# Raw Bass NCA step (conv, GELU MLP, 3x3 local attention): setup PSUM banks, DMA semaphores and loop peeling reworked

A Trainium2 kernel in raw Bass, reviewed for correctness before it was run.

## The reference

~~~python
import numpy as np
import jax
import jax.numpy as jnp
def _softmax(x, axis=-1):
    return jax.nn.softmax(x, axis=axis)
def _gelu(x):
    return jax.nn.gelu(x, approximate=True)
def _silu(x):
    return jax.nn.silu(x)
def _sigmoid(x):
    return jax.nn.sigmoid(x)
def _layernorm(x, axis=-1, eps=1e-05):
    m = jnp.mean(x, axis=axis, keepdims=True)
    v = jnp.var(x, axis=axis, keepdims=True)
    return (x - m) / jnp.sqrt(v + eps)
def _scatter_add(tgt, idx, src, axis=0):
    return tgt.at[idx].add(src)
def _segment_sum(src, seg, n):
    return jax.ops.segment_sum(src, seg, n)
kernel_name = 'mk_conv_seq_d1_conv_nhwc256_r2_3cfb64'
def setup_inputs(seed: int=0):
    np.random.seed(seed)
    _w = jnp.asarray
    def _rec_inputs():
        import jax
        import jax.numpy as jnp
        _gk = jax.random.key(seed)
        x = -0.0003929 + 0.9999 * jax.random.normal(jax.random.fold_in(_gk, 1), (16, 32, 32, 128), jnp.float32)
        return x
    x = _rec_inputs()
    def _L0_conv_setup():
        import math
        import jax, jax.numpy as jnp
        import numpy as np
        B, H, W, C = (16, 32, 32, 128)
        _POS = [(-1, -1), (-1, 0), (-1, 1), (0, -1), (0, 0), (0, 1), (1, -1), (1, 0), (1, 1)]
        def _local_attn(hn, w_qkv, b_qkv):
            Bb, Hh, Ww, Cc = hn.shape
            qkv = jnp.einsum('bhwc,dc->bhwd', hn, w_qkv) + b_qkv
            q, k, v = jnp.split(qkv, 3, axis=-1)
            kp = jnp.pad(k, ((0, 0), (1, 1), (1, 1), (0, 0)))
            vp = jnp.pad(v, ((0, 0), (1, 1), (1, 1), (0, 0)))
            scale = 1.0 / math.sqrt(Cc)
            scores = jnp.stack([(q * kp[:, 1 + dy:1 + dy + Hh, 1 + dx:1 + dx + Ww, :]).sum(-1) for dy, dx in _POS], axis=-1) * scale
            w = jax.nn.softmax(scores, axis=-1)
            out = jnp.zeros_like(v)
            for i, (dy, dx) in enumerate(_POS):
                out = out + w[..., i:i + 1] * vp[:, 1 + dy:1 + dy + Hh, 1 + dx:1 + dx + Ww, :]
            return out
        key = jax.random.key(seed)
        ks = jax.random.split(key, 6)
        return {'h': jax.random.normal(ks[0], (B, H, W, C), jnp.float32), 'w_perc': jax.random.normal(ks[1], (3 * C, 1, 3, 3), jnp.float32) * 0.1, 'b_perc': jnp.zeros((3 * C,), jnp.float32), 'w_up1': jax.random.normal(ks[2], (2 * C, 3 * C, 1, 1), jnp.float32) * 0.02, 'b_up1': jnp.zeros((2 * C,), jnp.float32), 'w_up2': jax.random.normal(ks[3], (C, 2 * C, 1, 1), jnp.float32) * 0.02, 'b_up2': jnp.zeros((C,), jnp.float32), 'w_qkv': jax.random.normal(ks[4], (3 * C, C), jnp.float32) * 0.02, 'b_qkv': jnp.zeros((3 * C,), jnp.float32)}
    _L0_conv_all = _L0_conv_setup()
    _L0_conv_in = {k: v for k, v in _L0_conv_all.items() if k in ('w_perc', 'b_perc', 'w_up1', 'b_up1', 'w_up2', 'b_up2', 'w_qkv', 'b_qkv')}
    del _L0_conv_all
    return {'x': x, 'L0_conv_w_perc': _L0_conv_in['w_perc'], 'L0_conv_b_perc': _L0_conv_in['b_perc'], 'L0_conv_w_up1': _L0_conv_in['w_up1'], 'L0_conv_b_up1': _L0_conv_in['b_up1'], 'L0_conv_w_up2': _L0_conv_in['w_up2'], 'L0_conv_b_up2': _L0_conv_in['b_up2'], 'L0_conv_w_qkv': _L0_conv_in['w_qkv'], 'L0_conv_b_qkv': _L0_conv_in['b_qkv']}
def reference(x, L0_conv_w_perc, L0_conv_b_perc, L0_conv_w_up1, L0_conv_b_up1, L0_conv_w_up2, L0_conv_b_up2, L0_conv_w_qkv, L0_conv_b_qkv):
    import jax
    import jax.numpy as jnp
    def _L0_conv_ref(h, w_perc, b_perc, w_up1, b_up1, w_up2, b_up2, w_qkv, b_qkv):
        import math
        import jax, jax.numpy as jnp
        import numpy as np
        B, H, W, C = (16, 32, 32, 128)
        _POS = [(-1, -1), (-1, 0), (-1, 1), (0, -1), (0, 0), (0, 1), (1, -1), (1, 0), (1, 1)]
        def _local_attn(hn, w_qkv, b_qkv):
            Bb, Hh, Ww, Cc = hn.shape
            qkv = jnp.einsum('bhwc,dc->bhwd', hn, w_qkv) + b_qkv
            q, k, v = jnp.split(qkv, 3, axis=-1)
            kp = jnp.pad(k, ((0, 0), (1, 1), (1, 1), (0, 0)))
            vp = jnp.pad(v, ((0, 0), (1, 1), (1, 1), (0, 0)))
            scale = 1.0 / math.sqrt(Cc)
            scores = jnp.stack([(q * kp[:, 1 + dy:1 + dy + Hh, 1 + dx:1 + dx + Ww, :]).sum(-1) for dy, dx in _POS], axis=-1) * scale
            w = jax.nn.softmax(scores, axis=-1)
            out = jnp.zeros_like(v)
            for i, (dy, dx) in enumerate(_POS):
                out = out + w[..., i:i + 1] * vp[:, 1 + dy:1 + dy + Hh, 1 + dx:1 + dx + Ww, :]
            return out
        Cc = h.shape[-1]
        x = jnp.transpose(h, (0, 3, 1, 2))
        perceived = jax.lax.conv_general_dilated(x, w_perc, window_strides=(1, 1), padding='SAME', feature_group_count=Cc, dimension_numbers=('NCHW', 'OIHW', 'NCHW')) + b_perc[None, :, None, None]
        hid = jnp.einsum('bphw,dp->bdhw', perceived, w_up1[:, :, 0, 0]) + b_up1[None, :, None, None]
        hid = jax.nn.gelu(hid, approximate=False)
        dx = jnp.einsum('bdhw,cd->bchw', hid, w_up2[:, :, 0, 0]) + b_up2[None, :, None, None]
        x_new = x + dx
        h_new = jnp.transpose(x_new, (0, 2, 3, 1))
        h_attn = _local_attn(h_new, w_qkv, b_qkv)
        return h_new + h_attn
    def _gn(v, G=32, eps=1e-05):
        B_, H_, W_, C_ = v.shape
        g = v.reshape(B_, H_, W_, G, C_ // G)
        m = jnp.mean(g, axis=(1, 2, 4), keepdims=True)
        s = jnp.var(g, axis=(1, 2, 4), keepdims=True)
        return ((g - m) / jnp.sqrt(s + eps)).reshape(v.shape)
    def _ln_c(v, eps=1e-06):
        m = jnp.mean(v, axis=-1, keepdims=True)
        s = jnp.var(v, axis=-1, keepdims=True)
        return (v - m) / jnp.sqrt(s + eps)
    def _ln_t(v, eps=1e-05):
        m = jnp.mean(v, axis=-1, keepdims=True)
        s = jnp.var(v, axis=-1, keepdims=True)
        return (v - m) / jnp.sqrt(s + eps)
    def _to_tokens(v):
        B_, H_, W_, C_ = v.shape
        return v.reshape(B_, H_ * W_, C_)
    def _from_tokens(t, like):
        return t.reshape(like.shape)
    x = _L0_conv_ref(x, L0_conv_w_perc, L0_conv_b_perc, L0_conv_w_up1, L0_conv_b_up1, L0_conv_w_up2, L0_conv_b_up2, L0_conv_w_qkv, L0_conv_b_qkv)
    return x
_drawn_inputs = setup_inputs
def setup_inputs(seed=0):
    import zlib
    import numpy as np
    out = dict(_drawn_inputs(seed))
    spreads = {'L0_conv_b_perc': (0.0, 0.8),
     'L0_conv_b_up1': (0.0, 0.524),
     'L0_conv_b_up2': (0.0, 0.1),
     'L0_conv_b_qkv': (0.0, 0.1)}
    factors = {'L0_conv_w_perc': 3.011, 'L0_conv_w_up1': 2.804}
    for name, (base, spread) in spreads.items():
        noise = np.random.default_rng([zlib.crc32(name.encode()), seed]).standard_normal(out[name].shape)
        drawn = base * np.exp(spread * noise) if base else spread * noise
        out[name] = jnp.asarray(drawn.astype(out[name].dtype))
    for name, factor in factors.items():
        out[name] = (out[name] * factor).astype(out[name].dtype)
    return out
~~~

## The kernel before

This version failed with a data race:

~~~text
PsumBankConflict: PSUM bank conflict (core 0): Activation READ(bank1) and the earlier DVE READ(bank1) both use PSUM bank 1, partitions 0-31, and nothing orders them: the earlier instruction is DVE instruction #3 and engine Activation is only synchronized with DVE instructions through #0. Two engines may not access one 2048-byte PSUM bank within the same 32-partition quadrant at the same time, reads included and whether or not their bytes overlap (here partitions 0-127 on DVE and 0-127 on Activation): the bank is one single-ported RAM per partition and the hardware does not arbitrate. On trn2 the NEFF runs to completion and NRT reports TRAINIUM_NC_ERROR_TYPE_PSUM_COLLISION (NRT_EXEC_COMPLETED_WITH_ERR, code 1004), a colliding read can return corrupted data and a colliding Activation or DVE write is mostly dropped; measured for every pairing of a PE write, an Activation read or write and a DVE read or write in one block, clean across quadrants and across banks. Order the two with a semaphore wait, or put them on different banks. (neuron-cc's scheduler fences such pairs, in a pass concourse does not run; Tile serializes the accesses to each PSUM bank.)
Prior Instruction I-1382 : DVE TensorCopy out=[dt.float32@w1T_set+512:[[768, 128], [1, 256]]] in=[dt.float32@bank1_set:[[512, 128], [1, 256]]]  update:S[wt_copied]++1
[cut]
~~~

~~~python
from contextlib import ExitStack
import numpy as np
import concourse.bass as bass
from concourse import mybir
from concourse.alu_op_type import AluOpType as ALU
ACT = mybir.ActivationFunctionType
AX = mybir.AxisListType
F32 = mybir.dt.float32
F32R = mybir.dt.float32r
BF16 = mybir.dt.bfloat16
P = 128
B, H, W, C = 16, 32, 32, 128
PIX = H * W
TR = P // W
T = H // TR
CH = 512
NCH = PIX // CH
CR = CH // W
HID = 2 * C
TAPS = [(dy, dx) for dy in range(3) for dx in range(3)]
HALO = 2 * W
NPAD = 6
SC = P + HALO + NPAD
NEG = -1e30
SCALE = float(C) ** -0.5
def window_masks():
    m = np.full((P, 4, SC), NEG, np.float32)
    for kind in range(4):
        for q in range(P):
            qy, qx = divmod(q, W)
            inside = 0
            for ky in range(-1, TR + 1):
                if abs(ky - qy) > 1 or (kind == 0 and ky < 0) or (kind == 3 and ky >= TR):
                    continue
                for kx in range(max(0, qx - 1), min(W, qx + 2)):
                    col = P + kx if ky < 0 else P + W + kx if ky >= TR else ky * W + kx
                    m[q, kind, col] = 0.0
                    inside += 1
            m[q, kind, P + HALO:P + HALO + 9 - inside] = 0.0
    return m
def build(nc, x, w_perc, b_perc, w_up1, b_up1, w_up2, b_up2, w_qkv, b_qkv, ident_c, mask_c, out):
    with ExitStack() as ctx:
        def sb(name, shape, dt=F32):
            return ctx.enter_context(nc.sbuf_tensor(name, shape, dt))
        def sem(name):
            return ctx.enter_context(nc.semaphore(name))
        bank = [ctx.enter_context(nc.psum_tensor(f"bank{i}", [P, CH], F32)) for i in range(8)]
        ident = sb("ident", [P, P])
        ident_bf = sb("ident_bf", [P, P], BF16)
        mask_f = sb("mask_f", [P, 4, SC])
        mask_bf = sb("mask_bf", [P, 4, SC], BF16)
        w1 = sb("w1", [P, 2, 3 * C])
        w2 = sb("w2", [P, HID])
        wqkv = sb("wqkv", [P, 3, C])
        wp = sb("wp", [P, 3, 9])
        bp = sb("bp", [P, 3])
        b1 = sb("b1", [P, 2])
        b2 = sb("b2", [P, 1])
        bqk = sb("bqk", [P, 2])
        bv = sb("bv", [P, C])
        w1T = sb("w1T", [P, 3, HID])
        w2T = sb("w2T", [P, 2, C])
        wqkvT = sb("wqkvT", [P, 3, C])
        b1eff = sb("b1eff", [P, 2])
        bq_s = sb("bq_s", [P, 1])
        weff = sb("weff", [P, 9, HID])
        whi = sb("whi", [P, 9, HID], F32R)
        wlo = sb("wlo", [P, 9, HID], F32R)
        x_in = sb("x_in", [P, 2, T, C])
        xhi = sb("xhi", [P, 2, H + 2, W + 2], F32R)
        xlo = sb("xlo", [P, 2, H + 2, W + 2], F32R)
        hid = sb("hid", [P, 2, PIX])
        h = sb("h", [P, PIX])
        q_sb = sb("q_sb", [P, PIX])
        k_sb = sb("k_sb", [P, PIX])
        v_sb = sb("v_sb", [P, T, C])
        v_halo = sb("v_halo", [HALO, T, C])
        negmax = sb("negmax", [P, T])
        psum_p = sb("psum_p", [P, T])
        rsum = sb("rsum", [P, T])
        p_sb = sb("p_sb", [P, T, SC])
        pt_main = sb("pt_main", [P, T, P])
        pt_halo = sb("pt_halo", [HALO, T, P])
        o_sb = sb("o_sb", [P, T, C])
        out_sb = sb("out_sb", [P, T, C])
        weights_in = sem("weights_in")
        x_loaded = sem("x_loaded")
        vh_done = sem("vh_done")
        stored = sem("stored")
        zeroed = sem("zeroed")
        wt_ready = sem("wt_ready")
        wt_copied = sem("wt_copied")
        b1_ready = sem("b1_ready")
        setup_dve = sem("setup_dve")
        whi_done = sem("whi_done")
        wlo_done = sem("wlo_done")
        consts_done = sem("consts_done")
        xt_ready = sem("xt_ready")
        conv_ready = sem("conv_ready")
        up_ready = sem("up_ready")
        q_ready = sem("q_ready")
        k_ready = sem("k_ready")
        v_ready = sem("v_ready")
        s_ready = sem("s_ready")
        pt_ready = sem("pt_ready")
        hp_ready = sem("hp_ready")
        o_ready = sem("o_ready")
        xhi_done = sem("xhi_done")
        hid_done = sem("hid_done")
        q_done = sem("q_done")
        p_done = sem("p_done")
        ptm_done = sem("ptm_done")
        xlo_done = sem("xlo_done")
        hx_done = sem("hx_done")
        h_done = sem("h_done")
        k_done = sem("k_done")
        v_done = sem("v_done")
        max_done = sem("max_done")
        pth_done = sem("pth_done")
        rsum_done = sem("rsum_done")
        om_done = sem("om_done")
        out_done = sem("out_done")
        x_dram = x.rearrange("b (t r) w c -> b (r w) t c", r=TR)
        out_dram = out.rearrange("b (t r) w c -> b (r w) t c", r=TR)
        N_W = 11
        def steady(eng, body):
            body(0, 0, True, False, True)
            with eng.Fori(0, (B - 2) // 2) as m:
                body(m * 2 + 1, 1, True, True, True)
                body(m * 2 + 2, 0, True, True, True)
            body(B - 1, 1, True, True, False)
            body(B, 0, False, True, False)
        def known_positive(n, base):
            return not isinstance(n, int) or n >= base
        block = ctx.enter_context(nc.Block())
        @block.sync
        def _(sp):
            sp.dma_start(ident[:, :], ident_c).then_inc(weights_in, 16)
            sp.dma_start(w1[:, :, :], w_up1.rearrange("(h p) k a b -> p h (k a b)", p=P)).then_inc(weights_in, 16)
            sp.dma_start(wp[:, :, :], w_perc.rearrange("(c m) a y x -> c m (a y x)", m=3)).then_inc(weights_in, 16)
            sp.dma_start(bp[:, :], b_perc.rearrange("(c m) -> c m", m=3)).then_inc(weights_in, 16)
            sp.dma_start(x_in[:, 0, :, :], x_dram[0]).then_inc(x_loaded, 16)
            sp.dma_start(b1[:, :], b_up1.rearrange("(h p) -> p h", p=P), allow_slow_non_contiguous=True).then_inc(weights_in, 16)
            sp.dma_start(w2[:, :], w_up2.rearrange("c k a b -> c (k a b)")).then_inc(weights_in, 16)
            sp.dma_start(wqkv[:, :, :], w_qkv.rearrange("(j p) c -> p j c", p=P)).then_inc(weights_in, 16)
            sp.dma_start(b2[:, :], b_up2.rearrange("(p a) -> p a", a=1)).then_inc(weights_in, 16)
            sp.dma_start(bqk[:, :], b_qkv[0:2 * C].rearrange("(j p) -> p j", p=P), allow_slow_non_contiguous=True).then_inc(weights_in, 16)
            sp.dma_start(bv[:, :], b_qkv[2 * C:3 * C].partition_broadcast(P)).then_inc(weights_in, 16)
            sp.dma_start(mask_f[:, :, :], mask_c).then_inc(weights_in, 16)
            sp.dma_start(x_in[:, 1, :, :], x_dram[1]).then_inc(x_loaded, 16)
            def body(n, par, conv, attn, more):
                if conv and (not isinstance(n, int) or n + 2 < B):
                    sp.wait_ge(xt_ready, n * 2 + 2)
                    sp.dma_start(x_in[:, par, :, :], x_dram[n + 2]).then_inc(x_loaded, 16)
                if attn:
                    sp.wait_ge(v_done, n * 2)
                    sp.dma_start(v_halo[0:W, 1:T, :], v_sb[P - W:P, 0:T - 1, :]).then_inc(vh_done, 16)
                    sp.dma_start(v_halo[W:HALO, 0:T - 1, :], v_sb[0:W, 1:T, :]).then_inc(vh_done, 16)
                    for g in range(2):
                        sp.wait_ge(out_done, n * 2 - 1 + g)
                        sp.dma_start(out_dram[n - 1][:, g * 4:g * 4 + 4, :],
                                     out_sb[:, g * 4:g * 4 + 4, :]).then_inc(stored, 16)
            body(0, 0, True, False, True)
            with sp.Fori(0, (B - 4) // 2) as m:
                body(m * 2 + 1, 1, True, True, True)
                body(m * 2 + 2, 0, True, True, True)
            for n in range(B - 3, B + 1):
                body(n, n % 2, n < B, True, False)
            sp.wait_ge(stored, 32 * B)
        @block.tensor
        def _(pe):
            pe.wait_ge(weights_in, 16 * N_W)
            for m in range(3):
                for g in range(2):
                    i = 2 * m + g
                    pe.transpose(bank[i // 4][:, (i % 4) * P:(i % 4 + 1) * P], w1[:, g, m:3 * C:3], ident[:, :])
            for g in range(2):
                pe.transpose(bank[1][:, (2 + g) * P:(3 + g) * P], w2[:, g * P:(g + 1) * P], ident[:, :])
            for j in range(3):
                last = pe.transpose(bank[2][:, j * P:(j + 1) * P], wqkv[:, j, :], ident[:, :])
            last.then_inc(wt_ready, 1)
            pe.wait_ge(wt_copied, 4)
            for g in range(2):
                for m in range(3):
                    last = pe.matmul(bank[3][:, g:g + 1], w1T[:, m, g * P:(g + 1) * P], bp[:, m:m + 1],
                                     start=(m == 0), stop=(m == 2))
            last.then_inc(b1_ready, 1)
            def transpose_x(n, par):
                pe.wait_ge(x_loaded, n * 16 + 16)
                if known_positive(n, 2):
                    pe.wait_ge(v_done, n * 2 - 2)
                for c in range(NCH):
                    for t in range(4):
                        last = pe.transpose(bank[4 + c][:, t * P:(t + 1) * P], x_in[:, par, c * 4 + t, :], ident[:, :])
                    last.then_inc(xt_ready, 1)
            def conv_half(n, par, g, second):
                c, half = divmod(g, 2)
                if not second:
                    if g == 0:
                        pe.wait_ge(xhi_done, n * 2 + 2)
                        pe.wait_ge(xlo_done, n * 2 + 2)
                    if g >= 2 or known_positive(n, 1):
                        pe.wait_ge(hid_done, n * 4 + (g - 1))
                steps = [(tap, a, b) for tap in range(9) for a, b in ((whi, xhi), (whi, xlo), (wlo, xhi))]
                cut = 14
                for i, (tap, a, b) in list(enumerate(steps))[cut if second else 0:None if second else cut]:
                    dy, dx = TAPS[tap]
                    r = c * CR + dy
                    last = pe.matmul(bank[g % 2][:, :], a[:, tap, half * P:(half + 1) * P],
                                     b[:, par, r:r + CR, dx:dx + W], start=(i == 0), stop=(i == 26))
                if second:
                    last.then_inc(conv_ready, 1)
            def scores(n, j):
                if j >= 2 or known_positive(n, 2):
                    pe.wait_ge(p_done, n * 8 + (2 * j - 10))
                s = bank[2 + j % 2]
                kinds = 0 if j == 0 else 2 if j == T // 2 - 1 else 1
                pe.matmul(s[:, 0:2 * SC], ident_bf[:, :],
                          mask_bf[:, kinds:kinds + 2, :].rearrange("p a b -> p (a b)"), start=True, stop=False,
                          skip_group_check=True)
                rows = k_sb[:, :].rearrange("p (r w) -> p r w", w=W)
                for u in range(2):
                    t = 2 * j + u
                    o = u * SC
                    qt = q_sb[:, t * P:(t + 1) * P]
                    pe.matmul(s[:, o:o + P], qt, k_sb[:, t * P:(t + 1) * P], start=False, stop=False,
                              skip_group_check=True)
                    lo, hi = (1 if t == 0 else 0), (1 if t == T - 1 else 2)
                    first = TR * t - 1 if lo == 0 else TR * t + TR
                    last = pe.matmul(s[:, o + P + lo * W:o + P + hi * W], qt,
                                     rows[:, first:first + (TR + 1) * (hi - lo - 1) + 1:TR + 1, :],
                                     start=False, stop=(u == 1), skip_group_check=True)
                last.then_inc(s_ready, 1)
            def transpose_p(n, g):
                pe.wait_ge(p_done, n * 8 + (4 * g - 4))
                if g == 0:
                    if not (isinstance(n, int) and n >= B - 0):
                        pass
                else:
                    pe.wait_ge(ptm_done, n * 2 - 1)
                    pe.wait_ge(pth_done, n * 2 - 1)
                for u in range(4):
                    pe.transpose(bank[4][:, u * P:(u + 1) * P], p_sb[:, 4 * g + u, 0:P], ident[:, :])
                for u in range(4):
                    last = pe.transpose(bank[5][0:HALO, u * P:(u + 1) * P], p_sb[:, 4 * g + u, P:P + HALO],
                                        ident[:, :])
                last.then_inc(pt_ready, 1)
            def transpose_h(n, g):
                if g == 1:
                    pe.wait_ge(out_done, n * 2 - 1)
                for u in range(4):
                    last = pe.transpose(bank[7][:, u * P:(u + 1) * P], h[:, (4 * g + u) * P:(4 * g + u + 1) * P],
                                        ident[:, :])
                last.then_inc(hp_ready, 1)
            def values(n, g):
                pe.wait_ge(ptm_done, n * 2 + (g - 1))
                pe.wait_ge(pth_done, n * 2 + (g - 1))
                if g == 0:
                    pe.wait_ge(vh_done, n * 32)
                for u in range(4):
                    t = 4 * g + u
                    pe.matmul(bank[6][:, u * P:(u + 1) * P], pt_main[:, t, :], v_sb[:, t, :], start=True, stop=False)
                    last = pe.matmul(bank[6][:, u * P:(u + 1) * P], pt_halo[:, t, :], v_halo[:, t, :], start=False,
                                     stop=True)
                last.then_inc(o_ready, 1)
            def body(n, par, conv, attn, more):
                a = n - 1
                if conv:
                    if isinstance(n, int) and n == 0:
                        transpose_x(0, 0)
                        pe.wait_ge(whi_done, 1)
                        pe.wait_ge(wlo_done, 1)
                    conv_half(n, par, 0, False)
                if attn:
                    pe.wait_ge(hid_done, n * 4)
                    if not conv:
                        pass
                    for c in range(NCH):
                        for half in range(2):
                            last = pe.matmul(bank[4 + c][:, :], w2T[:, half, :], hid[:, half, c * CH:(c + 1) * CH],
                                             start=(half == 0), stop=(half == 1))
                        last.then_inc(up_ready, 1)
                if conv:
                    conv_half(n, par, 0, True)
                    conv_half(n, par, 1, False)
                if attn:
                    for c in range(NCH):
                        pe.wait_ge(h_done, n * 2 + (c - 1))
                        pe.matmul(bank[4 + c][:, :], wqkvT[:, 0, :], h[:, c * CH:(c + 1) * CH], start=True,
                                  stop=True).then_inc(q_ready, 1)
                    if known_positive(n, 2):
                        pe.wait_ge(out_done, n * 2 - 2)
                    for c in range(NCH):
                        pe.matmul(bank[6 + c][:, :], wqkvT[:, 1, :], h[:, c * CH:(c + 1) * CH], start=True,
                                  stop=True).then_inc(k_ready, 1)
                if conv:
                    conv_half(n, par, 1, True)
                if attn:
                    for g in range(2):
                        pe.wait_ge(q_done, n * 2 + (g - 1))
                        for u in range(4):
                            t = 4 * g + u
                            last = pe.matmul(bank[4 + g][:, u * P:(u + 1) * P], h[:, t * P:(t + 1) * P],
                                             wqkvT[:, 2, :], start=True, stop=True)
                        last.then_inc(v_ready, 1)
                    pe.wait_ge(k_done, n * 2)
                    scores(n, 0)
                    scores(n, 1)
                if conv:
                    conv_half(n, par, 2, False)
                if more:
                    transpose_x(n + 1, 1 - par)
                if attn:
                    scores(n, 2)
                    scores(n, 3)
                if conv:
                    conv_half(n, par, 2, True)
                if attn:
                    if more:
                        pe.wait_ge(xlo_done, n * 2 + 4)
                    else:
                        pe.wait_ge(v_done, n * 2)
                    transpose_p(n, 0)
                if conv:
                    conv_half(n, par, 3, False)
                if attn:
                    transpose_h(n, 0)
                    values(n, 0)
                    transpose_p(n, 1)
                if conv:
                    conv_half(n, par, 3, True)
                if attn:
                    transpose_h(n, 1)
                    values(n, 1)
            steady(pe, body)
        @block.scalar
        def _(act):
            act.wait_ge(weights_in, 16 * N_W)
            nc.scalar.mul(bq_s[:, :], bqk[:, 0:1], SCALE).then_inc(consts_done, 1)
            nc.scalar.copy(ident_bf[:, :], ident[:, :]).then_inc(consts_done, 1)
            nc.scalar.copy(mask_bf[:, :, :], mask_f[:, :, :]).then_inc(consts_done, 1)
            act.wait_ge(wt_ready, 1)
            nc.scalar.copy(w2T[:, :, :], bank[1][:, 2 * P:4 * P].rearrange("p (h c) -> p h c", h=2)).then_inc(consts_done, 1)
            nc.scalar.copy(wqkvT[:, :, :], bank[2][:, 0:3 * P].rearrange("p (h c) -> p h c", h=3)).then_inc(wt_copied, 1)
            act.wait_ge(setup_dve, 27)
            nc.scalar.copy(whi[:, :, :], weff[:, :, :]).then_inc(whi_done, 1)
            def high_x(n, par):
                for c in range(NCH):
                    act.wait_ge(xt_ready, n * 2 + (c + 1))
                    if known_positive(n, 2):
                        act.wait_ge(h_done, n * 2 - 2)
                    nc.scalar.copy(xhi[:, par, 1 + c * CR:1 + (c + 1) * CR, 1:W + 1],
                                   bank[4 + c][:, :].rearrange("p (r w) -> p r w", w=W)).then_inc(xhi_done, 1)
            def gelu(n, g):
                c, half = divmod(g, 2)
                act.wait_ge(conv_ready, n * 4 + (g + 1))
                nc.scalar.activation(hid[:, half, c * CH:(c + 1) * CH], bank[g % 2][:, :], ACT.Gelu,
                                     bias=b1eff[:, half:half + 1]).then_inc(hid_done, 1)
            def body(n, par, conv, attn, more):
                if isinstance(n, int) and n == 0:
                    act.wait_ge(zeroed, 2)
                    high_x(0, 0)
                    act.wait_ge(setup_dve, 28)
                if attn and not conv:
                    pass
                if conv:
                    gelu(n, 0)
                if attn:
                    if isinstance(n, int) and n == 1:
                        act.wait_ge(consts_done, 4)
                    for c in range(NCH):
                        act.wait_ge(q_ready, n * 2 + (c - 1))
                        nc.scalar.activation(q_sb[:, c * CH:(c + 1) * CH], bank[4 + c][:, :], ACT.Identity,
                                             bias=bq_s[:, :], scale=SCALE).then_inc(q_done, 1)
                if conv:
                    gelu(n, 1)
                def exp(t):
                    if t % 2 == 0:
                        act.wait_ge(max_done, n * 4 + (t // 2 - 3))
                    s = bank[2 + (t // 2) % 2]
                    nc.scalar.activation(p_sb[:, t, :], s[:, (t % 2) * SC:(t % 2 + 1) * SC], ACT.Exp,
                                         bias=negmax[:, t:t + 1], accum_out=psum_p[:, t:t + 1]).then_inc(p_done, 1)
                if attn:
                    for t in range(4):
                        exp(t)
                if more:
                    high_x(n + 1, 1 - par)
                if attn:
                    for t in range(4, T):
                        exp(t)
                if conv:
                    gelu(n, 2)
                if attn:
                    for g in range(2):
                        act.wait_ge(pt_ready, n * 2 + (g - 1))
                        nc.scalar.copy(pt_main[:, 4 * g:4 * g + 4, :],
                                       bank[4][:, :].rearrange("p (t q) -> p t q", t=4)).then_inc(ptm_done, 1)
                if conv:
                    gelu(n, 3)
            steady(act, body)
        @block.vector
        def _(dve):
            dve.wait_ge(wt_ready, 1)
            nc.vector.tensor_copy(w1T[:, 0, :], bank[0][:, 0:HID]).then_inc(wt_copied, 1)
            nc.vector.tensor_copy(w1T[:, 1, :], bank[0][:, HID:2 * HID]).then_inc(wt_copied, 1)
            nc.vector.tensor_copy(w1T[:, 2, :], bank[1][:, 0:HID]).then_inc(wt_copied, 1)
            dve.wait_ge(wt_copied, 3)
            for tap in range(9):
                nc.vector.tensor_scalar(weff[:, tap, :], w1T[:, 0, :], wp[:, 0, tap:tap + 1], None,
                                        ALU.mult).then_inc(setup_dve, 1)
            for m in (1, 2):
                for tap in range(9):
                    dve.wait_ge(setup_dve, 9 * (m - 1) + tap + 1)
                    nc.vector.scalar_tensor_tensor(out=weff[:, tap, :], in0=w1T[:, m, :],
                                                   scalar=wp[:, m, tap:tap + 1], in1=weff[:, tap, :], op0=ALU.mult,
                                                   op1=ALU.add).then_inc(setup_dve, 1)
            dve.wait_ge(b1_ready, 1)
            nc.vector.tensor_tensor(b1eff[:, :], bank[3][:, 0:2], b1[:, :], ALU.add).then_inc(setup_dve, 1)
            dve.wait_ge(whi_done, 1)
            nc.vector.tensor_tensor(wlo[:, :, :], weff[:, :, :], whi[:, :, :].bitcast(F32),
                                    ALU.subtract).then_inc(wlo_done, 1)
            def low_x(n, par):
                for c in range(NCH):
                    dve.wait_ge(xhi_done, n * 2 + (c + 1))
                    rows = slice(1 + c * CR, 1 + (c + 1) * CR)
                    nc.vector.tensor_tensor(xlo[:, par, rows, 1:W + 1],
                                            bank[4 + c][:, :].rearrange("p (r w) -> p r w", w=W),
                                            xhi[:, par, rows, 1:W + 1].bitcast(F32),
                                            ALU.subtract).then_inc(xlo_done, 1)
            def row_max(n, j):
                dve.wait_ge(s_ready, n * 4 + (j - 3))
                nc.vector.tensor_reduce(negmax[:, 2 * j:2 * j + 2],
                                        bank[2 + j % 2][:, 0:2 * SC].rearrange("p (a b) -> p a b", a=2), AX.X,
                                        ALU.max, negate=True).then_inc(max_done, 1)
            def body(n, par, conv, attn, more):
                if isinstance(n, int) and n == 0:
                    low_x(0, 0)
                if attn:
                    res = 1 - par
                    for c in range(NCH):
                        rows = slice(1 + c * CR, 1 + (c + 1) * CR)
                        dve.wait_ge(up_ready, n * 2 + (c - 1))
                        nc.vector.scalar_tensor_tensor(
                            out=h[:, c * CH:(c + 1) * CH].rearrange("p (r w) -> p r w", w=W),
                            in0=bank[4 + c][:, :].rearrange("p (r w) -> p r w", w=W), scalar=b2[:, 0:1],
                            in1=xhi[:, res, rows, 1:W + 1].bitcast(F32), op0=ALU.add,
                            op1=ALU.add).then_inc(hx_done, 1)
                    for c in range(NCH):
                        dve.wait_ge(k_ready, n * 2 + (c - 1))
                        nc.vector.tensor_scalar(k_sb[:, c * CH:(c + 1) * CH], bank[6 + c][:, :], bqk[:, 1:2], None,
                                                ALU.add).then_inc(k_done, 1)
                    for g in range(2):
                        dve.wait_ge(v_ready, n * 2 + (g - 1))
                        nc.vector.tensor_tensor(v_sb[:, 4 * g:4 * g + 4, :],
                                                bank[4 + g][:, :].rearrange("p (t c) -> p t c", t=4),
                                                bv[:, :].unsqueeze(1).to_broadcast([P, 4, C]),
                                                ALU.add).then_inc(v_done, 1)
                    row_max(n, 0)
                    row_max(n, 1)
                if more:
                    low_x(n + 1, 1 - par)
                if attn:
                    row_max(n, 2)
                    row_max(n, 3)
                    for g in range(2):
                        dve.wait_ge(pt_ready, n * 2 + (g - 1))
                        nc.vector.tensor_copy(pt_halo[:, 4 * g:4 * g + 4, :],
                                              bank[5][0:HALO, :].rearrange("p (t q) -> p t q", t=4)).then_inc(pth_done, 1)
                        if g == 0:
                            nc.vector.reciprocal(rsum[:, :], psum_p[:, :]).then_inc(rsum_done, 1)
                            dve.wait_ge(rsum_done, n)
                        dve.wait_ge(o_ready, n * 2 + (g - 1))
                        nc.vector.tensor_tensor(o_sb[:, 4 * g:4 * g + 4, :],
                                                bank[6][:, :].rearrange("p (t c) -> p t c", t=4),
                                                rsum[:, 4 * g:4 * g + 4].unsqueeze(2).to_broadcast([P, 4, C]),
                                                ALU.mult).then_inc(om_done, 1)
                        dve.wait_ge(om_done, n * 2 + (g - 1))
                        dve.wait_ge(hp_ready, n * 2 + (g - 1))
                        if known_positive(n, 2):
                            dve.wait_ge(stored, n * 32 + (16 * g - 48))
                        nc.vector.tensor_tensor(out_sb[:, 4 * g:4 * g + 4, :], o_sb[:, 4 * g:4 * g + 4, :],
                                                bank[7][:, :].rearrange("p (t c) -> p t c", t=4),
                                                ALU.add).then_inc(out_done, 1)
            steady(dve, body)
        @block.gpsimd
        def _(pool):
            nc.gpsimd.memset(xhi[:, :, :, :].bitcast(F32), 0.0).then_inc(zeroed, 1)
            nc.gpsimd.memset(xlo[:, :, :, :].bitcast(F32), 0.0).then_inc(zeroed, 1)
            nc.gpsimd.memset(v_halo[:, :, :], 0.0).then_inc(zeroed, 1)
            def body(n, par, conv, attn, more):
                if attn:
                    for c in range(NCH):
                        rows = slice(1 + c * CR, 1 + (c + 1) * CR)
                        pool.wait_ge(hx_done, n * 2 + (c - 1))
                        hc = h[:, c * CH:(c + 1) * CH].rearrange("p (r w) -> p r w", w=W)
                        nc.gpsimd.tensor_tensor(hc, hc, xlo[:, 1 - par, rows, 1:W + 1].bitcast(F32),
                                                ALU.add).then_inc(h_done, 1)
            steady(pool, body)
_INS = ["x", "L0_conv_w_perc", "L0_conv_b_perc", "L0_conv_w_up1", "L0_conv_b_up1", "L0_conv_w_up2",
        "L0_conv_b_up2", "L0_conv_w_qkv", "L0_conv_b_qkv"]
def kernel(**inputs):
    import concourse.bacc as bacc
    from concourse.bass_utils import run_bass_kernel_spmd as run
    nc = bacc.Bacc("TRN2", target_bir_lowering=False, num_devices=1)
    arrays = {name: np.ascontiguousarray(inputs[name]) for name in _INS}
    arrays["identity"] = np.eye(P, dtype=np.float32)
    arrays["masks"] = window_masks()
    args = [nc.dram_tensor(name, a.shape, mybir.dt.from_np(a.dtype), kind="ExternalInput").ap()
            for name, a in arrays.items()]
    out = nc.dram_tensor("out", (B, H, W, C), F32, kind="ExternalOutput").ap()
    build(nc, *args, out)
    r = run(nc, [arrays], core_ids=[0])
    return r.results[0]["out"]
~~~

## The change

The kernel software-pipelines 16 images: body `n` runs the folded perception/up-projection conv of image `n` while it finishes the MLP output and local attention of image `n-1`. This revision moves the transposed `w2` to its own PSUM bank, so that ScalarE and VectorE no longer share bank 1 during setup. It also gives each in-flight DMA slot its own semaphore (`x_loaded[par]`, `stored[g]`) and counts all ScalarE constants on `consts_done`. Image 1 is peeled so that TensorE waits for those constants once, and VectorE now waits for all exponentials before it takes the reciprocal.

~~~diff
--- before.py
+++ after.py
@@ -83,11 +83,11 @@
         pt_halo = sb("pt_halo", [HALO, T, P])
         o_sb = sb("o_sb", [P, T, C])
         out_sb = sb("out_sb", [P, T, C])
         weights_in = sem("weights_in")
-        x_loaded = sem("x_loaded")
+        x_loaded = [sem(f"x_loaded{i}") for i in range(2)]
         vh_done = sem("vh_done")
-        stored = sem("stored")
+        stored = [sem(f"stored{i}") for i in range(2)]
         zeroed = sem("zeroed")
         wt_ready = sem("wt_ready")
         wt_copied = sem("wt_copied")
         b1_ready = sem("b1_ready")
@@ -124,11 +124,13 @@
         out_dram = out.rearrange("b (t r) w c -> b (r w) t c", r=TR)
         N_W = 11
         def steady(eng, body):
             body(0, 0, True, False, True)
-            with eng.Fori(0, (B - 2) // 2) as m:
-                body(m * 2 + 1, 1, True, True, True)
+            body(1, 1, True, True, True)
+            with eng.Fori(0, (B - 4) // 2) as m:
                 body(m * 2 + 2, 0, True, True, True)
+                body(m * 2 + 3, 1, True, True, True)
+            body(B - 2, 0, True, True, True)
             body(B - 1, 1, True, True, False)
             body(B, 0, False, True, False)
         def known_positive(n, base):
             return not isinstance(n, int) or n >= base
@@ -138,56 +140,52 @@
             sp.dma_start(ident[:, :], ident_c).then_inc(weights_in, 16)
             sp.dma_start(w1[:, :, :], w_up1.rearrange("(h p) k a b -> p h (k a b)", p=P)).then_inc(weights_in, 16)
             sp.dma_start(wp[:, :, :], w_perc.rearrange("(c m) a y x -> c m (a y x)", m=3)).then_inc(weights_in, 16)
             sp.dma_start(bp[:, :], b_perc.rearrange("(c m) -> c m", m=3)).then_inc(weights_in, 16)
-            sp.dma_start(x_in[:, 0, :, :], x_dram[0]).then_inc(x_loaded, 16)
+            sp.dma_start(x_in[:, 0, :, :], x_dram[0]).then_inc(x_loaded[0], 16)
             sp.dma_start(b1[:, :], b_up1.rearrange("(h p) -> p h", p=P), allow_slow_non_contiguous=True).then_inc(weights_in, 16)
             sp.dma_start(w2[:, :], w_up2.rearrange("c k a b -> c (k a b)")).then_inc(weights_in, 16)
             sp.dma_start(wqkv[:, :, :], w_qkv.rearrange("(j p) c -> p j c", p=P)).then_inc(weights_in, 16)
             sp.dma_start(b2[:, :], b_up2.rearrange("(p a) -> p a", a=1)).then_inc(weights_in, 16)
             sp.dma_start(bqk[:, :], b_qkv[0:2 * C].rearrange("(j p) -> p j", p=P), allow_slow_non_contiguous=True).then_inc(weights_in, 16)
             sp.dma_start(bv[:, :], b_qkv[2 * C:3 * C].partition_broadcast(P)).then_inc(weights_in, 16)
             sp.dma_start(mask_f[:, :, :], mask_c).then_inc(weights_in, 16)
-            sp.dma_start(x_in[:, 1, :, :], x_dram[1]).then_inc(x_loaded, 16)
+            sp.dma_start(x_in[:, 1, :, :], x_dram[1]).then_inc(x_loaded[1], 16)
             def body(n, par, conv, attn, more):
                 if conv and (not isinstance(n, int) or n + 2 < B):
                     sp.wait_ge(xt_ready, n * 2 + 2)
-                    sp.dma_start(x_in[:, par, :, :], x_dram[n + 2]).then_inc(x_loaded, 16)
+                    sp.dma_start(x_in[:, par, :, :], x_dram[n + 2]).then_inc(x_loaded[par], 16)
                 if attn:
                     sp.wait_ge(v_done, n * 2)
                     sp.dma_start(v_halo[0:W, 1:T, :], v_sb[P - W:P, 0:T - 1, :]).then_inc(vh_done, 16)
                     sp.dma_start(v_halo[W:HALO, 0:T - 1, :], v_sb[0:W, 1:T, :]).then_inc(vh_done, 16)
                     for g in range(2):
                         sp.wait_ge(out_done, n * 2 - 1 + g)
                         sp.dma_start(out_dram[n - 1][:, g * 4:g * 4 + 4, :],
-                                     out_sb[:, g * 4:g * 4 + 4, :]).then_inc(stored, 16)
-            body(0, 0, True, False, True)
-            with sp.Fori(0, (B - 4) // 2) as m:
-                body(m * 2 + 1, 1, True, True, True)
-                body(m * 2 + 2, 0, True, True, True)
-            for n in range(B - 3, B + 1):
-                body(n, n % 2, n < B, True, False)
-            sp.wait_ge(stored, 32 * B)
+                                     out_sb[:, g * 4:g * 4 + 4, :]).then_inc(stored[g], 16)
+            steady(sp, body)
+            for g in range(2):
+                sp.wait_ge(stored[g], 16 * B)
         @block.tensor
         def _(pe):
             pe.wait_ge(weights_in, 16 * N_W)
             for m in range(3):
                 for g in range(2):
                     i = 2 * m + g
                     pe.transpose(bank[i // 4][:, (i % 4) * P:(i % 4 + 1) * P], w1[:, g, m:3 * C:3], ident[:, :])
             for g in range(2):
-                pe.transpose(bank[1][:, (2 + g) * P:(3 + g) * P], w2[:, g * P:(g + 1) * P], ident[:, :])
+                pe.transpose(bank[6][:, g * P:(g + 1) * P], w2[:, g * P:(g + 1) * P], ident[:, :])
             for j in range(3):
                 last = pe.transpose(bank[2][:, j * P:(j + 1) * P], wqkv[:, j, :], ident[:, :])
             last.then_inc(wt_ready, 1)
-            pe.wait_ge(wt_copied, 4)
+            pe.wait_ge(wt_copied, 3)
             for g in range(2):
                 for m in range(3):
                     last = pe.matmul(bank[3][:, g:g + 1], w1T[:, m, g * P:(g + 1) * P], bp[:, m:m + 1],
                                      start=(m == 0), stop=(m == 2))
             last.then_inc(b1_ready, 1)
             def transpose_x(n, par):
-                pe.wait_ge(x_loaded, n * 16 + 16)
+                pe.wait_ge(x_loaded[par], n * 8 + (8 if par else 16))
                 if known_positive(n, 2):
                     pe.wait_ge(v_done, n * 2 - 2)
                 for c in range(NCH):
                     for t in range(4):
@@ -271,11 +269,11 @@
                         pe.wait_ge(whi_done, 1)
                         pe.wait_ge(wlo_done, 1)
                     conv_half(n, par, 0, False)
                 if attn:
+                    if isinstance(n, int) and n == 1:
+                        pe.wait_ge(consts_done, 5)
                     pe.wait_ge(hid_done, n * 4)
-                    if not conv:
-                        pass
                     for c in range(NCH):
                         for half in range(2):
                             last = pe.matmul(bank[4 + c][:, :], w2T[:, half, :], hid[:, half, c * CH:(c + 1) * CH],
                                              start=(half == 0), stop=(half == 1))
@@ -339,10 +337,10 @@
             nc.scalar.mul(bq_s[:, :], bqk[:, 0:1], SCALE).then_inc(consts_done, 1)
             nc.scalar.copy(ident_bf[:, :], ident[:, :]).then_inc(consts_done, 1)
             nc.scalar.copy(mask_bf[:, :, :], mask_f[:, :, :]).then_inc(consts_done, 1)
             act.wait_ge(wt_ready, 1)
-            nc.scalar.copy(w2T[:, :, :], bank[1][:, 2 * P:4 * P].rearrange("p (h c) -> p h c", h=2)).then_inc(consts_done, 1)
-            nc.scalar.copy(wqkvT[:, :, :], bank[2][:, 0:3 * P].rearrange("p (h c) -> p h c", h=3)).then_inc(wt_copied, 1)
+            nc.scalar.copy(w2T[:, :, :], bank[6][:, 0:2 * P].rearrange("p (h c) -> p h c", h=2)).then_inc(consts_done, 1)
+            nc.scalar.copy(wqkvT[:, :, :], bank[2][:, 0:3 * P].rearrange("p (h c) -> p h c", h=3)).then_inc(consts_done, 1)
             act.wait_ge(setup_dve, 27)
             nc.scalar.copy(whi[:, :, :], weff[:, :, :]).then_inc(whi_done, 1)
             def high_x(n, par):
                 for c in range(NCH):
@@ -366,9 +364,9 @@
                 if conv:
                     gelu(n, 0)
                 if attn:
                     if isinstance(n, int) and n == 1:
-                        act.wait_ge(consts_done, 4)
+                        act.wait_ge(consts_done, 5)
                     for c in range(NCH):
                         act.wait_ge(q_ready, n * 2 + (c - 1))
                         nc.scalar.activation(q_sb[:, c * CH:(c + 1) * CH], bank[4 + c][:, :], ACT.Identity,
                                              bias=bq_s[:, :], scale=SCALE).then_inc(q_done, 1)
@@ -466,8 +464,9 @@
                         dve.wait_ge(pt_ready, n * 2 + (g - 1))
                         nc.vector.tensor_copy(pt_halo[:, 4 * g:4 * g + 4, :],
                                               bank[5][0:HALO, :].rearrange("p (t q) -> p t q", t=4)).then_inc(pth_done, 1)
                         if g == 0:
+                            dve.wait_ge(p_done, n * 8)
                             nc.vector.reciprocal(rsum[:, :], psum_p[:, :]).then_inc(rsum_done, 1)
                             dve.wait_ge(rsum_done, n)
                         dve.wait_ge(o_ready, n * 2 + (g - 1))
                         nc.vector.tensor_tensor(o_sb[:, 4 * g:4 * g + 4, :],
@@ -476,9 +475,9 @@
                                                 ALU.mult).then_inc(om_done, 1)
                         dve.wait_ge(om_done, n * 2 + (g - 1))
                         dve.wait_ge(hp_ready, n * 2 + (g - 1))
                         if known_positive(n, 2):
-                            dve.wait_ge(stored, n * 32 + (16 * g - 48))
+                            dve.wait_ge(stored[g], n * 16 - 16)
                         nc.vector.tensor_tensor(out_sb[:, 4 * g:4 * g + 4, :], o_sb[:, 4 * g:4 * g + 4, :],
                                                 bank[7][:, :].rearrange("p (t c) -> p t c", t=4),
                                                 ALU.add).then_inc(out_done, 1)
             steady(dve, body)
~~~

## The check

The check is the build for the chip, then a run in the instruction-level simulator with its race detector on. The run must end, and the outputs must be finite and agree with the reference within bounds. The ways it can end:

A. it passes
B. a data race: two accesses to the same memory (SBUF, PSUM or DRAM) that nothing orders, a PSUM bank conflict among them
C. a semaphore race: a wait that different increments can meet, or an increment or clear that is not ordered with a wait and can change what the wait sees
D. deadlock or hang: instructions wait on each other for ever, whether the build finds the cycle, the simulator stops, or the run times out
E. NaN or inf turns up in an output or on the way
F. wrong values: finite, but they differ from the reference by more than the check allows
G. a read of memory that was never written or still holds another tile's data, or an access out of bounds
H. the build refuses the kernel: no space, an operand or instruction that the hardware rules do not allow, or a check of the builder such as low-precision accumulation
I. the chip stops the program with an error

## The review, before the run

**Setup banks.** VectorE reads banks 0 and 1. ScalarE reads banks 6 (`w2T`) and 2 (`wqkvT`). TensorE then writes bank 3 after `pe.wait_ge(wt_copied, 3)`, so the reported bank-1 pair is gone.
- The convs reuse banks 0 and 1 after that same wait.
- Banks 2 and 6 are next written by TensorE in body 1, after `pe.wait_ge(consts_done, 5)`. ScalarE makes exactly five such increments: `bq_s`, `ident_bf`, `mask_bf`, `w2T`, `wqkvT`.
- Bank 3 is read for `b1eff`, which precedes `wlo_done` on VectorE. TensorE waits for `wlo_done`.

**Trip counts.** `steady` now runs 0, 1, then `m=0..5` giving 2..13, then 14, 15, 16. Parities match: even is 0, odd is 1. The largest dynamic load is `x_dram[13+2]`, and n=14 and n=15 load nothing.

**DMA semaphores.**
- `x_loaded[par]`: even n needs `8n+16` (n=0:16, n=2:32), odd n needs `8n+8` (n=1:16, n=3:32). The next load on a parity follows `xt_ready >= 2n+2`, so at most one is in flight per semaphore.
- `stored[g]`: body n waits for `16n-16`, which is n-1 complete stores. The final `16*B` matches 16 stores per half.
- `vh_done`: two DMAs share it, but `32n` needs both in full. The next pair follows a `v_done` that depends on TensorE having passed that wait.
- `weights_in`: eleven DMAs, and the wait is for all 176.

**Banks 4 and 5 (most reused).** The order in body n is `up`, q, v, next x, P^T.
- `up` to q is closed by `h_done`, and q to v by `q_done`.
- v to x is closed by `v_done >= 2n`.
- x to P^T is closed by `xlo_done >= 2n+4`, or `v_done >= 2n` when there is no next x.
- The two P^T groups, and then the next `up`, are closed by `ptm_done` and `pth_done`. `low_x` reads a bank only after ScalarE's `xhi_done` for it.

**Other banks.**
- Banks 6 and 7: k waits for `out_done >= 2n-2`; `transpose_h` and `values` follow `k_done`; the second group waits for `out_done >= 2n-1`.
- Banks 2 and 3: `p_done >= 8n+2j-10` is the last exp on that bank (j=2 gives two exps of this body), and exp itself follows `max_done`.
- Banks 0 and 1: `hid_done >= 4n+g-1` is the previous GELU on that bank.

**SBUF reuse.**
- `xhi` and `xlo` are overwritten after `h_done >= 2n`, and after ScalarE has passed `conv_ready` for image n-1.
- `hid` is overwritten by `gelu(n,0)` only after `conv_ready`, which TensorE raises after `up`.
- `v_sb`, `v_halo`, `p_sb`, `pt_*`, `q_sb`, `k_sb` and `negmax` are protected by TensorE program order through the ready semaphores.
- `psum_p` is now read after `dve.wait_ge(p_done, n * 8)`, all eight exps. The next overwrite follows a later `row_max`.
- Same-engine reads of `w1T`, `weff`, `rsum`, `o_sb` and `bq_s` all have waits.

**Deadlock.** The new `p_done` wait needs exps 4..7, which need only `row_max` 2 and 3, issued earlier on VectorE, and `high_x`, fed by an earlier `transpose_x`. Stores depend on `out_done`, and on the `xt_ready` and `v_done` waits ahead of them in SP's order. No cycle was found.

**Values.**
- The channel order `3c+m`, the tap order, the halo rows (step `TR+1`) and the zero-score padding (at most 5 of 6 columns) match the zero-padded softmax.
- The mask matmul writes all 396 columns before anything accumulates onto them. Masked scores stay finite, so exp gives 0.
- The three-term hi/lo split keeps the conv near fp32.

**Least trusted place.** The third memset, `v_halo`, has no direct wait, since ScalarE waits only for `zeroed >= 2`. The chain runs Pool memset, later Pool `h_done`, TensorE, VectorE `v_done`, then the SP DMA. It holds because a later completion on one engine covers earlier ones.

A 80%, B 6%, C 4%, D 2%, E 1%, F 4%, G 1%, H 1%, I 1%.

Forecast: A

## The result

The version passed the check.

## Why

The run of the version before decides one thing: it stopped on ScalarE and VectorE both reading bank 1 during setup. The version after passes with that sharing removed. The other edits were never run separately, so for them the argument rests on counting the code.

**Setup banks.** `w2` is now transposed into `bank[6]`. VectorE's setup copies read banks 0 and 1, and ScalarE's read banks 6 and 2.
- TensorE first rewrites banks 2 and 6 in body 1, with the mask matmul of `scores` and the k matmul. Both follow `pe.wait_ge(consts_done, 5)`, and ScalarE makes exactly five such increments.
- Bank 3 would have been a bad home for `w2`. The `b1` matmuls write it after only `pe.wait_ge(wt_copied, 3)`, which covers no ScalarE copy.
- Banks 4 and 5 would have been no better, since `transpose_x(0, 0)` writes them without waiting on any ScalarE copy.
- Bank 2 has no room: 384 + 256 columns exceed 512.

**The peeled image.** The new TensorE wait and the old ScalarE wait sit under `isinstance(n, int) and n == 1`. In the version before, image 1 was the first trip of a `Fori`, so `n` was not an int and that ScalarE wait was never emitted. `body(1, 1, True, True, True)` makes the guard true. Adding the TensorE wait without the peel would have emitted nothing. The order of banks 2 and 6 would then have rested on TensorE's waits for `whi_done` and `hid_done`, which ScalarE raises after those copies in its own order.

**`wt_copied`.** ScalarE used to increment it beside VectorE's three copies, so `dve.wait_ge(wt_copied, 3)` could be met by a mixture. Now only VectorE increments it, and both waits for 3 mean all of `w1T`.

**DMA counts.** `n * 8 + (8 if par else 16)` gives 16, 32, … on each parity. Each new load follows `sp.wait_ge(xt_ready, n * 2 + 2)`, so one load per semaphore is in flight. `dve.wait_ge(stored[g], n * 16 - 16)` asks for n-1 full stores of half `g`, and bodies 1 to n-1 issue exactly that many. The final `16 * B` matches sixteen stores per half. Keeping the old `n * 32` form on the split semaphores would have asked for counts that never arrive.

**Reciprocal.** `psum_p` has eight columns. The first `pt_ready` proves only `p_done` of `n * 8 - 4`, which is four exponentials of this body. `dve.wait_ge(p_done, n * 8)` covers all eight. It cannot lock: exponentials 4 to 7 need `row_max` 2 and 3 and `high_x`, and all the VectorE work behind those comes earlier in VectorE's order.

**Loop range.** Bodies 0 and 1, then 2 to 13 from six trips, then 14, 15 and 16. The largest dynamic load is image 15.

**Scores.** The mask matmul opens the group over all 396 columns, and later matmuls use `start=False`, so each adds onto written data.

The printed error is only the first one found in the version before. It does not show whether the checker would also have objected to the shared DMA semaphores, to `wt_copied` or to the early reciprocal. Those single-change versions were not run.

## On a chip

Nothing shown ran on a chip. The activation pages of the Trainium skill give exp a measured error of up to 165 ULP for inputs in [1, 2) on trn2 and allow it a budget of 400. The Vector engine page also warns that dense completion increments from several engines can deadlock on trn2; here every ScalarE, VectorE and GpSimd compute instruction increments a semaphore, and whether that matters was not run.

## The review in hindsight

The forecast was right. The deciding step was the first paragraph. It assigned each setup bank to one reading engine, then named the first TensorE rewrite of banks 2 and 6 and the wait of five in front of it. Working the DMA thresholds out per parity and per half closed the next largest risk.

One link was left unstated. The review relied on `pe.wait_ge(consts_done, 5)` without saying that the line exists only because body 1 is now called with a Python integer. With image 1 still inside `Fori`, the guard `isinstance(n, int) and n == 1` would be false at build time and no wait would be emitted. The unguarded `pe.wait_ge(hid_done, n * 4)` would still have come after those ScalarE copies, by the reasoning the review used for `v_halo`, so the missing line alone need not have been a race. The trip list 0, 1, 2..13 held that fact but was used only for parities and load bounds.

The doubt about the `v_halo` memset was sound to raise. Its answer also holds on the eight GpSimd cores: the later `tensor_tensor` completes only when every core has finished, and each core works through its instructions in order.

## What to carry to other kernels

When data moves to another PSUM bank to end a conflict, list every engine that reads or writes the new bank and find the first later write to it. Unordered reads by two engines in one quadrant of a bank count as a conflict too.
A wait guarded by `isinstance(n, int) and n == 1` is emitted only where that trip is unrolled, so check which calls pass an integer.
For DMAs in flight together, use one semaphore per slot unless every wait needs all of them in full, and recompute every threshold, the final wait included. The Trainium skill's page "DMA: Bandwidth & Descriptors" explains that a shared count can be filled by parts of two transfers.
